# A change to a kernel

A Trainium2 kernel in Tile for eight cores. Each change is traced through the code before it is run; then its result is given, and at the end why.

## The inputs

From the reference program:

~~~python
kernel_name = 'mk_seq_postln_d1_jaxref_r8_73e5c8'
~~~

The reference program's inputs, by name, type and shape, before any split over the cores:

~~~text
L0_attn_x: bfloat16 [2, 1024, 256]
L0_attn_w_dkv: bfloat16 [256, 64]
L0_attn_w_kr: bfloat16 [256, 64]
L0_attn_w_uk: bfloat16 [64, 2048]
L0_attn_w_uv: bfloat16 [64, 2048]
L0_attn_w_dq: bfloat16 [256, 192]
L0_attn_w_qr: bfloat16 [192, 1024]
L0_attn_w_uq: bfloat16 [192, 2048]
L0_attn_w_o: bfloat16 [2048, 256]
L0_ffn_w1: bfloat16 [682, 256]
L0_ffn_w3: bfloat16 [682, 256]
L0_ffn_w2: bfloat16 [256, 682]
~~~

## The kernel

This version passes the check below. Lines that stand in the diff are not repeated here, as marked.

~~~python
import numpy as np
import ml_dtypes
from contextlib import ExitStack
import concourse.bass as bass
import concourse.tile as tile
from concourse import mybir
BF = mybir.dt.bfloat16
HF = mybir.dt.float16
F32 = mybir.dt.float32
ACT = mybir.ActivationFunctionType
ALU = mybir.AluOpType
AX = mybir.AxisListType
S = 1024
D = 256
TOK = 256
HID = 682
HS = 86
# ... lines 18 to 23 stand in the diff
        "L0_attn_x": ("core_a", None, None),
        "L0_attn_w_uq": (None, ALL8),
        "L0_attn_w_uk": (None, ALL8),
        "L0_attn_w_uv": (None, ALL8),
        "L0_attn_w_o": (ALL8, None),
        "L0_ffn_w2": (ALL8, None),
    }
def _tables():
    inv = 1.0 / 10000.0 ** (np.arange(0, 64, 2, dtype=np.float32) / 64.0)
    ang = np.arange(S, dtype=np.float32)[:, None] * inv[None, :].astype(np.float32)
    cc = np.repeat(np.cos(ang).T, 2, axis=0)
    ss = np.repeat(np.sin(ang).T, 2, axis=0)
    ss[0::2] *= -1.0
    full = np.stack([np.concatenate([cc, cc]), np.concatenate([ss, ss])], axis=1)
    keys = np.concatenate([full[0:64, :, 0:512], full[64:128, :, 512:1024]], axis=0)
    return np.ascontiguousarray(full).astype(np.float16), np.ascontiguousarray(keys).astype(np.float16)
def kernel(tc: tile.TileContext, ins: dict, outs: list) -> None:
    nc = tc.nc
    x = ins["L0_attn_x"]
    g = lambda n: ins["L0_attn_" + n]
    f = lambda n: ins["L0_ffn_" + n]
    out = outs[0]
    groups = [list(range(8))]
    full_np, keys_np = _tables()
    table = nc.inline_tensor(full_np, name="rope_tab")
    ktable = nc.inline_tensor(keys_np, name="rope_keys")
    eye_h = nc.inline_tensor(np.eye(128, dtype=np.float16), name="eye_h")
    eye_b = nc.inline_tensor(np.eye(128, dtype=ml_dtypes.bfloat16), name="eye_b")
    mk = np.ones((8, 128), np.float32)
    mk[7, 0:6] = 0.0
    mask_t = nc.inline_tensor(mk, name="mask_t")
# ... lines 55 to 63 stand in the diff
        eyeh = cp.tile([128, 128], HF, name="eyeh")
# ... lines 65 to 103 stand in the diff
        for i, n in enumerate(("w1", "w3")):
            nc.sync.dma_start(out=w13[:, i, :], in_=f(n)[bass.ds(hoff, HS), :])
# ... lines 106 to 136 stand in the diff
        def swap(dst, src, eng):
            d = dst.rearrange("p (i two) -> p i two", two=2)
            v = src.rearrange("p (i two) -> p i two", two=2)
            for b in range(2):
                eng.tensor_copy(d[:, :, b], v[:, :, 1 - b])
        wks = cp.tile([128, 2, 64], BF, name="wks")
# ... lines 143 to 236 stand in the diff
        part_all = cp.tile([128, 8, 3], F32, name="part_all")
# ... lines 238 to 297 stand in the diff
            st = wp.tile([128, 6], F32, name="st")
# ... lines 299 to 377 stand in the diff
~~~

## The check

Each version is built for the chip and then run in the instruction-level simulator with its race detector on. The run must end, and the outputs must be finite and agree with the reference within bounds. A version can fail by a data race, a semaphore race, a deadlock, NaN or inf, wrong values, a read of memory that it has not written, or a refusal by the build. The simulator fills memory that was never written with NaN and refuses most reads of bytes that still belong to an earlier tile. Tile gives a tile its slot at its first write; tiles of one tag take their slots in the order in which the code first writes them, while other ready work may be reordered; a deadlock over slots is found when the kernel is built.

## Change 1, to the kernel above

~~~diff
--- before.py
+++ after.py
@@ -18,6 +18,9 @@
 SHIFT = 60.0
 SCALE = float(1.0 / np.sqrt(np.float32(192.0)))
 EPS = 1e-5
+R_LO = float(np.exp(-80.0))
+R_HI = float(np.exp(60.0))
+BIAS = -SHIFT
 ALL8 = ("core_a", "core_b", "hbm")
 def input_shard_spec():
     return {
@@ -55,9 +58,8 @@
     with ExitStack() as es:
         cp = es.enter_context(tc.sbuf_pool(name="const", bufs=1))
         wp = es.enter_context(tc.sbuf_pool(name="work", bufs=2))
-        ppool = es.enter_context(tc.sbuf_pool(name="pt", bufs=4))
+        ppool = es.enter_context(tc.sbuf_pool(name="pt", bufs=5))
         psS = es.enter_context(tc.psum_pool(name="psS", bufs=2))
-        psA = es.enter_context(tc.psum_pool(name="psA", bufs=1))
         psB = es.enter_context(tc.psum_pool(name="psB", bufs=1))
         xb = [cp.tile([128, 4, 256], BF, name=f"xb{i}") for i in range(2)]
         eyeb = cp.tile([128, 128], BF, name="eyeb")
@@ -65,39 +67,34 @@
         wuqs = cp.tile([128, 2, 256], BF, name="wuqs")
         wuks = cp.tile([64, 256], BF, name="wuks")
         wk = cp.tile([128, 2, 192], BF, name="wk")
-        wdq = cp.tile([128, 2, 256], BF, name="wdq")
+        wdq = cp.tile([128, 2, 192], BF, name="wdq")
         kt = cp.tile([128, 2, 512], HF, name="kt")
         qt = cp.tile([128, 2, TOK], HF, name="qt")
         wqr = cp.tile([128, 1024], BF, name="wqr")
-        wqr2 = cp.tile([128, 1024], BF, name="wqr2")
-        wqr2r = cp.tile([128, 1024], BF, name="wqr2r")
+        wqr2 = cp.tile([64, 1024], BF, name="wqr2")
         wqrs = cp.tile([128, 1024], BF, name="wqrs")
+        wqr2s = cp.tile([64, 1024], BF, name="wqr2s")
         wuvs = cp.tile([64, 256], BF, name="wuvs")
         wos = cp.tile([128, 2, 256], BF, name="wos")
         w13 = cp.tile([HS, 2, 256], BF, name="w13")
         w2s = cp.tile([32, 688], BF, name="w2s")
         xo = cp.tile([128, 2, 256], BF, name="xo")
         mask = cp.tile([128, 1], F32, name="mask")
-        nc.sync.dma_start(out=xb[0][:], in_=x[0, 0:512].rearrange("(t p) d -> p t d", p=128))
-        nc.sync.dma_start(out=xb[1][:], in_=x[0, 512:1024].rearrange("(t p) d -> p t d", p=128))
-        nc.scalar.dma_start(out=eyeb[:], in_=eye_b[:, :])
-        nc.scalar.dma_start(out=wuqs[:, 0, :], in_=g("w_uq")[0:128, :])
-        nc.scalar.dma_start(out=wuqs[0:64, 1, :], in_=g("w_uq")[128:192, :])
-        nc.scalar.dma_start(out=wuqs[64:128, 1, :], in_=g("w_uq")[128:192, :])
-        nc.scalar.dma_start(out=wuks[:], in_=g("w_uk")[:, :])
+        nc.sync.dma_start(out=eyeb[:], in_=eye_b[:, :])
+        nc.scalar.dma_start(out=xb[0][:], in_=x[0, 0:512].rearrange("(t p) d -> p t d", p=128))
+        nc.sync.dma_start(out=wuqs[:, 0, :], in_=g("w_uq")[0:128, :])
+        nc.sync.dma_start(out=wuqs[0:64, 1, :], in_=g("w_uq")[128:192, :])
+        nc.sync.dma_start(out=wuks[:], in_=g("w_uk")[:, :])
+        nc.scalar.dma_start(out=xb[1][:], in_=x[0, 512:1024].rearrange("(t p) d -> p t d", p=128))
+        nc.scalar.dma_start(out=wdq[:], in_=g("w_dq").rearrange("(c p) n -> p c n", p=128))
+        nc.scalar.dma_start(out=wqr[:], in_=g("w_qr")[0:128, :])
         nc.sync.dma_start(out=wk[:, :, 0:64], in_=g("w_kr").rearrange("(c p) n -> p c n", p=128))
         nc.sync.dma_start(out=wk[:, :, 64:128], in_=g("w_dkv").rearrange("(c p) n -> p c n", p=128))
-        nc.scalar.dma_start(out=wdq[:, :, 0:192], in_=g("w_dq").rearrange("(c p) n -> p c n", p=128))
-        nc.sync.dma_start(out=wqr[:], in_=g("w_qr")[0:128, :])
         nc.sync.dma_start(out=kt[:], in_=ktable[:, :, :])
-        nc.sync.dma_start(out=wqr2[0:64, :], in_=g("w_qr")[128:192, :])
-        nc.sync.dma_start(out=wqr2r[64:128, :], in_=g("w_qr")[128:192, :])
         pid = nc.sync.partition_id()
         off = (pid % 4) * TOK
+        nc.sync.dma_start(out=wqr2[:], in_=g("w_qr")[128:192, :])
         nc.sync.dma_start(out=qt[:], in_=table[:, :, bass.ds(off, TOK)])
-        nc.sync.dma_start(out=eyeh[:], in_=eye_h[:, :])
-        nc.sync.dma_start(out=wuvs[:], in_=g("w_uv")[:, :])
-        nc.sync.dma_start(out=wos[:], in_=g("w_o").rearrange("(h p) n -> p h n", p=128))
         hoff = nc.s_assert_within(pid * HS - (pid // 7) * 6, 0, HID - HS,
                                   skip_runtime_bounds_check_because="pid <= 7, and pid // 7 takes the last slice back to HID - HS")
         nc.gpsimd.memset(w2s[:, 602:608], 0.0)
@@ -106,31 +103,50 @@
         nc.sync.dma_start(out=w2s[:, 0:602], in_=f("w2")[:, 0:602])
         nc.sync.dma_start(out=w2s[:, 608:688], in_=f("w2")[:, 602:682])
         nc.sync.dma_start(out=mask[:], in_=mask_t[bass.ds(pid, 1), :].rearrange("a p -> p a"))
+        nc.sync.dma_start(out=wuvs[:], in_=g("w_uv")[:, :])
+        nc.sync.dma_start(out=wos[:], in_=g("w_o").rearrange("(h p) n -> p h n", p=128))
+        nc.sync.dma_start(out=eyeh[:], in_=eye_h[:, :])
         nc.sync.dma_start(out=xo[:], in_=x[0, bass.ds(off, TOK), :].rearrange("(t p) d -> p t d", p=128))
         mhalf = cp.tile([128, 1], F32, name="mhalf")
         nc.gpsimd.memset(mhalf[:], -0.5)
         ones = cp.tile([128, 128], F32, name="ones")
         nc.gpsimd.memset(ones[:], 1.0)
-        nshift = cp.tile([128, 1], F32, name="nshift")
-        nc.gpsimd.memset(nshift[:], -SHIFT)
+        warm = cp.tile([128, 1], F32, name="warm")
+        nc.scalar.activation(warm[:], mhalf[:], ACT.Exp)
         pid_pe = nc.tensor.partition_id()
         off_pe = (pid_pe % 4) * TOK
+        es.enter_context(tc.manual_schedule(engines={mybir.EngineType.PE}))
+        def s_tile(dt=F32):
+            return psS.tile([128, 2, 512], dt, name="ps_s")
+        def bank(tag, shape, dt=F32):
+            return psB.tile(shape, dt, name="ps_" + tag)
         wqk_all = cp.tile([128, 8, 256], HF, name="wqk_all")
         wvo_all = cp.tile([128, 8, 256], HF, name="wvo_all")
         wqk_own = cp.tile([128, 256], HF, name="wqk_own")
-        tT = cp.tile([128, 640], BF, name="tT")
-        p = psA.tile([128, 640], BF, name="ps_a")
+        tT = cp.tile([128, 512], BF, name="tT")
+        xT = cp.tile([128, 2, S], BF, name="xT")
+        def x_t(n):
+            p = s_tile(BF)
+            for c in range(2):
+                for t in range(4):
+                    nc.tensor.transpose(p[:, c, t * 128:(t + 1) * 128], xb[n][:, t, c * 128:(c + 1) * 128], eyeb[:])
+            nc.vector.tensor_copy(xT[:, 0, n * 512:(n + 1) * 512], p[:, 0, :])
+            nc.scalar.copy(xT[:, 1, n * 512:(n + 1) * 512], p[:, 1, :])
+        p = bank("L", [128, 512], BF)
         for h in range(2):
-            for r in range(2):
-                nc.tensor.transpose(p[:, (h * 2 + r) * 128:(h * 2 + r + 1) * 128], wuqs[:, r, h * 128:(h + 1) * 128], eyeb[:])
-            nc.tensor.transpose(p[:, 512 + h * 64:576 + h * 64], wuks[:, h * 128:(h + 1) * 128], eyeb[0:64, 0:64])
+            nc.tensor.transpose(p[:, h * 192:h * 192 + 128], wuqs[:, 0, h * 128:(h + 1) * 128], eyeb[:])
+            nc.tensor.transpose(p[:, h * 192 + 128:h * 192 + 192], wuqs[0:64, 1, h * 128:(h + 1) * 128], eyeb[0:64, 0:64])
+            nc.tensor.transpose(p[:, 384 + h * 64:448 + h * 64], wuks[:, h * 128:(h + 1) * 128], eyeb[0:64, 0:64])
         nc.vector.tensor_copy(tT[:], p[:])
-        p = psB.tile([128, 2, 128], F32, name="ps_l")
-        for r in range(2):
-            for h in range(2):
-                nc.tensor.matmul(p[:, r, (1 - h) * 64:(2 - h) * 64], tT[:, (h * 2 + r) * 128:(h * 2 + r + 1) * 128],
-                                 tT[:, 512 + h * 64:576 + h * 64], start=True, stop=True)
-        nc.vector.tensor_copy(wqk_own[:], p[:].rearrange("p r n -> p (r n)"))
+        x_t(0)
+        p = bank("L", [128, 2, 128])
+        for h in range(2):
+            nc.tensor.matmul(p[:, 0, (1 - h) * 64:(2 - h) * 64], tT[:, h * 192:h * 192 + 128], tT[:, 384 + h * 64:448 + h * 64], start=True, stop=True)
+        for h in range(2):
+            nc.tensor.matmul(p[0:64, 1, (1 - h) * 64:(2 - h) * 64], tT[:, h * 192 + 128:h * 192 + 192], tT[:, 384 + h * 64:448 + h * 64], start=True, stop=True)
+        nc.gpsimd.memset(wqk_own[64:128, 128:256], 0.0)
+        nc.vector.tensor_copy(wqk_own[:, 0:128], p[:, 0, :])
+        nc.vector.tensor_copy(wqk_own[0:64, 128:256], p[0:64, 1, :])
         with tc.collective(replica_groups=groups, shared_outs=[wqk_all[:]], sems=1) as cc:
             inc = cc.remote_dma_broadcast_einops(wqk_all[:], wqk_own[:], remote_sem=cc.sems[0], repeat="R p f -> S p R f")
             cc.wait_inc(cc.sems[0], inc, acquire=[wqk_all[:]])
@@ -143,94 +159,114 @@
         for c in range(2):
             swap(wks[:, c, :], wk[:, c, 0:64], nc.gpsimd)
         nc.gpsimd.tensor_copy(wk[:, :, 128:192], wk[:, :, 64:128])
-        nc.gpsimd.tensor_copy(wdq[:, :, 192:256], wdq[:, :, 128:192])
         for hf in range(2):
             sl = slice(hf * 512, hf * 512 + 512)
             swap(wqrs[:, sl], wqr[:, sl], nc.gpsimd)
-            swap(wqr2[64:128, sl], wqr2r[64:128, sl], nc.gpsimd)
-        xT = cp.tile([128, 2, S], BF, name="xT")
-        for n in range(2):
-            p = psS.tile([128, 2, 512], BF, name="ps_s")
+            swap(wqr2s[:, sl], wqr2[:, sl], nc.gpsimd)
+        x_t(1)
+        cq = cp.tile([128, 2, TOK], HF, name="cq")
+        pc = bank("A", [128, 2, 256])
+        for m, mm in ((0, 128), (1, 64)):
             for c in range(2):
-                for t in range(4):
-                    nc.tensor.transpose(p[:, c, t * 128:(t + 1) * 128], xb[n][:, t, c * 128:(c + 1) * 128], eyeb[:])
-            nc.vector.tensor_copy(xT[:, 0, n * 512:(n + 1) * 512], p[:, 0, :])
-            nc.scalar.copy(xT[:, 1, n * 512:(n + 1) * 512], p[:, 1, :])
-        cq = cp.tile([128, 2, TOK], HF, name="cq")
-        pc = psA.tile([128, 2, 256], F32, name="ps_a")
-        for m in range(2):
-            for c in range(2):
-                nc.tensor.matmul(pc[:, m, :], wdq[:, c, m * 128:(m + 1) * 128], xT[:, c, bass.ds(off_pe, TOK)], start=c == 0, stop=c == 1)
-        nc.vector.tensor_copy(cq[:], pc[:])
+                nc.tensor.matmul(pc[0:mm, m, :], wdq[:, c, m * 128:m * 128 + mm], xT[:, c, bass.ds(off_pe, TOK)], start=c == 0, stop=c == 1)
+        nc.vector.tensor_copy(cq[:, 0, :], pc[:, 0, :])
+        nc.scalar.copy(cq[0:64, 1, :], pc[0:64, 1, :])
         kn = cp.tile([128, S], HF, name="kn")
         kf = cp.tile([128, S], HF, name="kf")
-        pk = psS.tile([128, 2, 512], F32, name="ps_s")
+        pk = s_tile()
         for i, wsrc in enumerate((wk, wks)):
             for c in range(2):
                 for n in range(2):
                     nc.tensor.matmul(pk[n * 64:n * 64 + 64, i, :], wsrc[:, c, 0:64], xT[:, c, n * 512:(n + 1) * 512], start=c == 0, stop=c == 1)
-        pl = psS.tile([128, 2, 512], F32, name="ps_s")
+        ta = wp.tile([128, 2, 512], HF, name="kta")
+        nc.vector.tensor_tensor(out=ta[:], in0=pk[:], in1=kt[:], op=ALU.mult)
+        pl = s_tile()
         for n in range(2):
             for c in range(2):
                 nc.tensor.matmul(pl[:, n, :], wk[:, c, 64:192], xT[:, c, n * 512:(n + 1) * 512], start=c == 0, stop=c == 1)
-        ta = wp.tile([128, 2, 512], HF, name="kta")
-        nc.vector.tensor_tensor(out=ta[:], in0=pk[:], in1=kt[:], op=ALU.mult)
         nc.scalar.copy(kn[64:128, :], pl[64:128].rearrange("p n k -> p (n k)"))
         nc.vector.tensor_tensor(out=kn[0:64, 0:512], in0=ta[0:64, 0], in1=ta[0:64, 1], op=ALU.add)
         nc.vector.tensor_tensor(out=kf[64:128, 512:1024], in0=ta[64:128, 0], in1=ta[64:128, 1], op=ALU.add)
+        nc.scalar.copy(kf[0:64, :], pl[0:64].rearrange("p n k -> p (n k)"))
         nc.vector.tensor_copy(kn[0:64, 512:1024], kf[64:128, 512:1024])
         nc.vector.tensor_copy(kf[64:128, 0:512], kn[0:64, 0:512])
-        nc.scalar.copy(kf[0:64, :], pl[0:64].rearrange("p n k -> p (n k)"))
         v1 = cp.tile([128, 8, 65], HF, name="v1")
         nc.gpsimd.memset(v1[:, :, 64:65], 1.0)
         def values():
-            pv = psB.tile([128, 8, 64], F32, name="ps_l")
+            pv = bank("O", [128, 8, 64])
             for t in range(8):
                 for c in range(2):
                     nc.tensor.matmul(pv[:, t, :], xT[:, c, t * 128:(t + 1) * 128], wk[:, c, 64:128], start=c == 0, stop=c == 1)
             nc.vector.tensor_copy(v1[:, :, 0:64], pv[:])
-        olat = cp.tile([128, 2, 16, 64], HF, name="olat")
-        lsum = cp.tile([128, 2, 16], F32, name="lsum")
-        qs = {}
-        def qprep(j):
-            ab = psA.tile([128, 2, 512], F32, name="ps_a")
+        qh = [cp.tile([128, 2, 2, 2, 128], HF, name=f"qh{m}") for m in range(4)]
+        def rope_q(j, early):
+            m, i = divmod(j, 2)
             sl = slice(j * 128, (j + 1) * 128)
-            nc.tensor.matmul(ab[:, 0, 0:256], wqr[:, sl], cq[:, 0, :], start=True, stop=False)
-            nc.tensor.matmul(ab[:, 1, 0:256], wqrs[:, sl], cq[:, 0, :], start=True, stop=False)
-            nc.tensor.matmul(ab[:, 0, 0:256], wqr2[0:64, sl], cq[0:64, 1, :], start=False, stop=True)
-            nc.tensor.matmul(ab[:, 1, 0:256], wqr2[64:128, sl], cq[64:128, 1, :], start=False, stop=True)
-            pq = psB.tile([128, 256], F32, name="ps_l")
+            if early:
+                ab = s_tile()[:, :, 0:256]
+            else:
+                ab = bank("A", [128, 2, 256])[:]
+            for k, (u, w) in enumerate(((wqr, wqr2), (wqrs, wqr2s))):
+                nc.tensor.matmul(ab[:, k, :], u[:, sl], cq[:, 0, :], start=True, stop=False)
+                nc.tensor.matmul(ab[:, k, :], w[:, sl], cq[0:64, 1, :], start=False, stop=True)
+            tq = wp.tile([128, 2, 256], HF, name="qta")
+            nc.vector.tensor_tensor(out=tq[:], in0=ab, in1=qt[:], op=ALU.mult)
+            for par in range(2):
+                r = slice(par * 64, par * 64 + 64)
+                t = tq[r].rearrange("p k (b q) -> p k b q", b=2)
+                eng = nc.vector if early else nc.gpsimd
+                eng.tensor_tensor(out=qh[m][r, :, par, i, :], in0=t[:, 0], in1=t[:, 1], op=ALU.add)
+        def lat_q(j):
+            m, i = divmod(j, 2)
+            pq = bank("L", [128, 2, 128])
             nc.tensor.matmul(pq[:], wqk_all[:, j, 0:128], cq[:, 0, :], start=True, stop=False)
             nc.tensor.matmul(pq[:], wqk_all[0:64, j, 128:256], cq[0:64, 1, :], start=False, stop=True)
-            tq = wp.tile([128, 2, 256], HF, name="qta")
-            nc.vector.tensor_tensor(out=tq[:], in0=ab[:, :, 0:256], in1=qt[:], op=ALU.mult)
-            q = cp.tile([128, 2, 256], HF, name=f"qh{j}")
-            nc.gpsimd.tensor_tensor(out=q[0:64, 0, :], in0=tq[0:64, 0, :], in1=tq[0:64, 1, :], op=ALU.add)
-            nc.gpsimd.tensor_tensor(out=q[64:128, 1, :], in0=tq[64:128, 0, :], in1=tq[64:128, 1, :], op=ALU.add)
-            nc.vector.tensor_copy(q[64:128, 0, :], pq[64:128, :])
-            nc.vector.tensor_copy(q[0:64, 1, :], pq[0:64, :])
-            qs[j] = q
-        pts = {}
-        def scores(h, b):
-            q = qs[h // 2]
-            k = kn if h % 2 == 0 else kf
-            pt = ppool.tile([128, 8, 128], BF, name="ptile")
-            ps = psS.tile([128, 8, 128], F32, name="ps_s")
-            for kb in range(8):
-                nc.tensor.matmul(ps[:, kb, :], k[:, kb * 128:(kb + 1) * 128], q[:, h % 2, b * 128:(b + 1) * 128], start=True, stop=True)
-            nc.scalar.activation(pt[:], ps[:], ACT.Exp, bias=nshift[:], scale=SCALE)
-            pts[h] = pt
-        def pvmm(j, b):
-            po = psB.tile([128, 2, 65], F32, name="ps_o")
+            nc.vector.tensor_copy(qh[m][64:128, :, 0, i, :], pq[64:128])
+            nc.vector.tensor_copy(qh[m][0:64, :, 1, i, :], pq[0:64])
+        olat = [[cp.tile([128, 2, 2, 64], HF, name=f"olat{b}{m}") for m in range(4)] for b in range(2)]
+        rsum = cp.tile([128, 2, 4, 2, 2], F32, name="rsum")
+        pts, pos, accs, oTs = {}, {}, {}, {}
+        def chunk(i):
+            return i // 16, (i // 4) % 4, (i // 2) % 2, i % 2
+        def scores(i):
+            b, m, par, kh = chunk(i)
+            k = kf if par else kn
+            ps = psS.tile([128, 4, 256], F32, name="ps_s")
+            for kb in range(4):
+                kk = (kh * 4 + kb) * 128
+                nc.tensor.matmul(ps[:, kb, :], k[:, kk:kk + 128], qh[m][:, b, par, :, :].rearrange("p i q -> p (i q)"), start=True, stop=True)
+            pt = ppool.tile([128, 4, 2, 128], BF, name="ptile")
+            nc.scalar.activation(pt[:].rearrange("p k i q -> p k (i q)"), ps[:], ACT.Exp, bias=BIAS, scale=SCALE)
+            pts[i] = pt
+        def normalize(po, b, m, par):
+            l = rsum[:, b, m, par, :]
+            nc.vector.reciprocal(l, po[:, :, 64])
+            nc.vector.tensor_tensor(out=olat[b][m][:, :, par, :], in0=po[:, :, 0:64], in1=l.unsqueeze(2).to_broadcast([128, 2, 64]), op=ALU.mult)
+        def pv(i):
+            b, m, par, kh = chunk(i)
+            if kh == 0:
+                pos[0] = bank("O", [128, 2, 65])
+            po = pos[0]
+            pt = pts.pop(i)
+            for u in range(2):
+                for kb in range(4):
+                    nc.tensor.matmul(po[:, u, :], pt[:, kb, u, :], v1[:, kh * 4 + kb, :], start=kh == 0 and kb == 0 and u == 0, stop=kh == 1 and kb == 3 and u == 1)
+            if kh == 1:
+                normalize(po, b, m, par)
+        def o_t(b, m, tag):
+            p = bank(tag, [128, 2, 128], HF)
             for i in range(2):
-                pt = pts.pop(2 * j + i)
-                for kb in range(8):
-                    nc.tensor.matmul(po[:, i, :], pt[:, kb, :], v1[:, kb, :], start=kb == 0, stop=kb == 7)
-            nc.vector.tensor_copy(lsum[:, b, 2 * j:2 * j + 2], po[:, :, 64])
-            rc = wp.tile([128, 2], F32, name="rc")
-            nc.vector.reciprocal(rc[:], lsum[:, b, 2 * j:2 * j + 2])
-            nc.vector.tensor_tensor(out=olat[:, b, 2 * j:2 * j + 2, :], in0=po[:, :, 0:64],
-                                    in1=rc[:].unsqueeze(2).to_broadcast([128, 2, 64]), op=ALU.mult)
+                nc.tensor.transpose(p[:, i, :], olat[b][m][:, i].rearrange("p h l -> p (h l)"), eyeh[:])
+            oT = wp.tile([128, 2, 128], HF, name="oT")
+            nc.vector.tensor_copy(oT[:], p[:])
+            oTs[b, m] = oT
+        def proj(b, m):
+            if m == 0:
+                accs[b] = bank("C", [128, 256])
+                nc.tensor.matmul(accs[b][:], eyeb[:], xo[:, b, :], start=True, stop=False)
+            oT = oTs.pop((b, m))
+            for i in range(2):
+                nc.tensor.matmul(accs[b][:], oT[:, i, :], wvo_all[:, 2 * m + i, :], start=False, stop=m == 3 and i == 1)
         sc = cp.tile([128, 8], F32, name="sc")
         neg = cp.tile([128, 3], F32, name="neg")
         part = cp.tile([128, 3], F32, name="part")
@@ -238,60 +274,63 @@
         ffn_own = cp.tile([128, 536], BF, name="ffn_own")
         ffn_all = cp.tile([128, 8, 536], BF, name="ffn_all")
         w13T = cp.tile([128, 4, 688], BF, name="w13T")
-        def prep_wvo():
-            wuvT = cp.tile([128, 128], BF, name="wuvT")
-            p = psB.tile([128, 128], BF, name="ps_o")
+        wuvT = cp.tile([128, 128], BF, name="wuvT")
+        wvo_own = cp.tile([128, 256], HF, name="wvo_own")
+        q13 = cp.tile([HS, 2, 256], BF, name="q13")
+        q2 = cp.tile([32, 688], BF, name="q2")
+        def gather(dst, src):
+            with tc.collective(replica_groups=groups, shared_outs=[dst[:]], sems=1) as cc:
+                inc = cc.remote_dma_broadcast_einops(dst[:], src[:], remote_sem=cc.sems[0], repeat="R p f -> S p R f")
+                cc.wait_inc(cc.sems[0], inc, acquire=[dst[:]])
+        def abs_sums():
+            nc.gpsimd.memset(part[:], 0.0)
+            ab = wp.tile([128, 688], BF, name="abscr")
+            for i in range(2):
+                nc.scalar.activation(ab[0:HS, 0:256], w13[:, i, :], ACT.Abs, accum_out=part[0:HS, i:i + 1])
+            nc.scalar.activation(ab[0:32, :], w2s[:], ACT.Abs, accum_out=part[0:32, 2:3])
+            nc.vector.tensor_scalar(out=part[:, 0:2], in0=part[:, 0:2], scalar1=mask[:, 0:1], scalar2=None, op0=ALU.mult)
+            gather(part_all, part)
+        def wvo_a():
+            p = bank("L", [128, 128], BF)
             for h in range(2):
                 nc.tensor.transpose(p[:, h * 64:h * 64 + 64], wuvs[:, h * 128:(h + 1) * 128], eyeb[0:64, 0:64])
             nc.vector.tensor_copy(wuvT[:], p[:])
-            p = psB.tile([128, 256], F32, name="ps_o")
+        def wvo_b():
+            p = bank("L", [128, 256])
             for h in range(2):
                 nc.tensor.matmul(p[h * 64:h * 64 + 64, :], wuvT[:, h * 64:h * 64 + 64], wos[:, h, :], start=True, stop=True)
-            wvo_own = cp.tile([128, 256], HF, name="wvo_own")
             nc.vector.tensor_copy(wvo_own[:], p[:])
-            nc.gpsimd.memset(part[:], 0.0)
-            with nc.allow_low_precision(reason="fp32 sums"):
-                for i in range(2):
-                    nc.vector.tensor_reduce(part[0:HS, i:i + 1], w13[:, i, :], axis=AX.X, op=ALU.add, apply_absolute_value=True)
-                nc.vector.tensor_reduce(part[0:32, 2:3], w2s[:], axis=AX.X, op=ALU.add, apply_absolute_value=True)
-            nc.vector.tensor_scalar(out=part[:, 0:2], in0=part[:, 0:2], scalar1=mask[:, 0:1], scalar2=None, op0=ALU.mult)
-            with tc.collective(replica_groups=groups, shared_outs=[wvo_all[:], part_all[:]], sems=1) as cc:
-                inc = cc.remote_dma_broadcast_einops(wvo_all[:], wvo_own[:], remote_sem=cc.sems[0], repeat="R p f -> S p R f")
-                inc += cc.remote_dma_broadcast_einops(part_all[:], part[:], remote_sem=cc.sems[0], repeat="R p f -> S p R f")
-                cc.wait_inc(cc.sems[0], inc, acquire=[wvo_all[:], part_all[:]])
-        def prep_ffn():
+            gather(wvo_all, wvo_own)
+        def scales():
             tot = wp.tile([128, 3], F32, name="tot")
             nc.vector.tensor_reduce(tot[:], part_all[:].rearrange("p r k -> p k r"), axis=AX.X, op=ALU.add)
-            p3 = psB.tile([128, 3], F32, name="ps_o")
+            p3 = bank("L", [128, 3])
             nc.tensor.matmul(p3[:], ones[:], tot[:], start=True, stop=True)
             nc.vector.tensor_scalar(out=sc[:, 0:3], in0=p3[:], scalar1=1.0 / (HID * D), scalar2=None, op0=ALU.mult)
             nc.vector.tensor_scalar(out=sc[:, 3:6], in0=sc[:, 0:3], scalar1=0.5, scalar2=None, op0=ALU.mult)
             nc.vector.tensor_scalar(out=neg[:], in0=sc[:, 0:3], scalar1=-0.5, scalar2=None, op0=ALU.mult)
             nc.vector.tensor_tensor(out=sc[:, 6:7], in0=sc[:, 0:1], in1=sc[:, 1:2], op=ALU.mult)
             nc.vector.tensor_tensor(out=sc[:, 6:7], in0=sc[:, 6:7], in1=sc[:, 5:6], op=ALU.mult)
-            q13 = cp.tile([HS, 2, 256], BF, name="q13")
-            q2 = cp.tile([32, 688], BF, name="q2")
             for i, (src, dst, n) in enumerate(((w13[:, 0, :], q13[:, 0, :], HS), (w13[:, 1, :], q13[:, 1, :], HS), (w2s[:], q2[:], 32))):
                 lo = wp.tile([128, 688], BF, name="lo")
                 m = src.shape[1]
                 nc.vector.tensor_scalar(out=lo[0:n, 0:m], in0=src, scalar1=neg[0:n, i:i + 1], scalar2=None, op0=ALU.is_lt)
-                nc.vector.tensor_scalar(out=dst, in0=src, scalar1=sc[0:n, 3 + i:4 + i], scalar2=None, op0=ALU.is_gt)
-                nc.vector.tensor_tensor(out=dst, in0=dst, in1=lo[0:n, 0:m], op=ALU.subtract)
-            p = psB.tile([128, 4, HS], BF, name="ps_o")
+                nc.vector.scalar_tensor_tensor(out=dst, in0=src, scalar=sc[0:n, 3 + i:4 + i], in1=lo[0:n, 0:m], op0=ALU.is_gt, op1=ALU.subtract)
+        def ffn_a():
+            p = bank("L", [128, 4, HS], BF)
             for i in range(2):
                 for c in range(2):
                     nc.tensor.transpose(p[:, c * 2 + i, :], q13[:, i, c * 128:(c + 1) * 128], eyeb[0:HS, 0:HS])
             nc.vector.tensor_copy(ffn_own[:, 0:344], p[:].rearrange("p a b -> p (a b)"))
-            p = psB.tile([128, 6, 32], BF, name="ps_o")
+        def ffn_b():
+            p = bank("L", [128, 6, 32], BF)
             for k in range(6):
                 m = min(128, 688 - k * 128)
                 nc.tensor.transpose(p[0:m, k, :], q2[:, k * 128:k * 128 + m], eyeb[0:32, 0:32])
             nc.gpsimd.memset(ffn_own[:, 504:536], 0.0)
             nc.vector.tensor_copy(ffn_own[:, 344:504], p[:, 0:5, :].rearrange("p a b -> p (a b)"))
             nc.vector.tensor_copy(ffn_own[0:48, 504:536], p[0:48, 5, :])
-            with tc.collective(replica_groups=groups, shared_outs=[ffn_all[:]], sems=1) as cc:
-                inc = cc.remote_dma_broadcast_einops(ffn_all[:], ffn_own[:], remote_sem=cc.sems[0], repeat="R p f -> S p R f")
-                cc.wait_inc(cc.sems[0], inc, acquire=[ffn_all[:]])
+            gather(ffn_all, ffn_own)
             for a in range(4):
                 nc.gpsimd.tensor_copy(w13T[:, a, :].rearrange("p (r h) -> p r h", r=8), ffn_all[:, :, a * HS:(a + 1) * HS])
         def layernorm(dst, src):
@@ -299,79 +338,93 @@
             mv = wp.tile([128, 2], F32, name="mv")
             nc.vector.bn_stats(st[:], src)
             nc.vector.bn_aggr(mv[:], st[:])
+            rs = wp.tile([128, 1], F32, name="rs")
             ve = wp.tile([128, 1], F32, name="ve")
             nc.vector.tensor_scalar(out=ve[:], in0=mv[:, 1:2], scalar1=EPS, scalar2=None, op0=ALU.add)
-            rs = wp.tile([128, 1], F32, name="rs")
             nc.gpsimd.tensor_tensor(out=rs[:], in0=ve[:], in1=mhalf[:, 0:1], op=ALU.pow)
             nc.vector.tensor_scalar(out=dst, in0=src, scalar1=mv[:, 0:1], scalar2=rs[:], op0=ALU.subtract, op1=ALU.mult)
-        every = [cp.tile([128, 8, 256], BF, name=f"every{b}") for b in range(2)]
-        def tail(b):
-            oT = wp.tile([128, 8, 128], HF, name="oT")
-            p = psA.tile([128, 8, 128], HF, name="ps_a")
-            for j in range(8):
-                nc.tensor.transpose(p[:, j, :], olat[:, b, 2 * j:2 * j + 2, :].rearrange("p h l -> p (h l)"), eyeh[:])
-            nc.vector.tensor_copy(oT[:], p[:])
-            p = psA.tile([128, 256], F32, name="ps_a")
-            for j in range(8):
-                nc.tensor.matmul(p[:], oT[:, j, :], wvo_all[:, j, :], start=j == 0, stop=j == 7)
-            xa = wp.tile([128, 256], F32, name="xa")
-            nc.vector.tensor_tensor(out=xa[:], in0=p[:], in1=xo[:, b, :], op=ALU.add)
-            x1 = wp.tile([128, 256], F32, name="x1")
-            layernorm(x1[:], xa[:])
+        every = [cp.tile([128, 8, 256], BF, name="every0"), cp.tile([128, 8, 272], BF, name="every1")]
+        y = [cp.tile([128, 256], BF, name="y0"), cp.tile([128, 272], BF, name="y1")]
+        nc.gpsimd.memset(y[1][:, 256:272], 1.0)
+        st8 = {}
+        def t_norm(b):
             x1h = wp.tile([128, 256], HF, name="x1h")
-            nc.vector.tensor_copy(x1h[:], x1[:])
+            layernorm(x1h[:], accs[b][:])
+            st8[b, "x1h"] = x1h
+        def t_tr(b):
             x1T = wp.tile([128, 2, 128], HF, name="x1T")
-            p = psB.tile([128, 2, 128], HF, name="ps_l")
+            p = bank("L", [128, 2, 128], HF)
             for c in range(2):
-                nc.tensor.transpose(p[:, c, :], x1h[:, c * 128:(c + 1) * 128], eyeh[:])
+                nc.tensor.transpose(p[:, c, :], st8[b, "x1h"][:, c * 128:(c + 1) * 128], eyeh[:])
             nc.vector.tensor_copy(x1T[:], p[:])
-            gT = wp.tile([128, 6, 128], BF, name="gT")
-            th = wp.tile([128, 6, 128], F32, name="th")
-            for half in range(2):
-                p = psA.tile([128, 2, 512], F32, name="ps_a")
-                for kk in range(3):
-                    k = half * 3 + kk
-                    m = min(128, 688 - k * 128)
-                    for i in range(2):
-                        for c in range(2):
-                            nc.tensor.matmul(p[0:m, i, kk * 128:(kk + 1) * 128], w13T[:, c * 2 + i, k * 128:k * 128 + m], x1T[:, c, :], start=c == 0, stop=c == 1)
-                for (lo, hi, m) in ((0, 3, 128),) if half == 0 else ((0, 2, 128), (2, 3, 48)):
-                    hs = slice(half * 3 + lo, half * 3 + hi)
-                    h1 = p[0:m, 0, lo * 128:hi * 128].rearrange("p (k t) -> p k t", t=128)
-                    h3 = p[0:m, 1, lo * 128:hi * 128].rearrange("p (k t) -> p k t", t=128)
-                    nc.scalar.activation(th[0:m, hs, :], h1, ACT.Tanh, scale=sc[0:m, 3:4])
-                    nc.vector.scalar_tensor_tensor(out=th[0:m, hs, :], in0=th[0:m, hs, :], scalar=1.0, in1=h1, op0=ALU.add, op1=ALU.mult)
-                    nc.vector.tensor_tensor(out=gT[0:m, hs, :], in0=th[0:m, hs, :], in1=h3, op=ALU.mult)
-            p = psB.tile([128, 256], F32, name="ps_l")
+            st8[b, "x1T"] = x1T
+            st8[b, "gT"] = wp.tile([128, 6, 128], BF, name="gT")
+        def t_up(b, n, wide):
+            x1T, gT = st8[b, "x1T"], st8[b, "gT"]
+            p = s_tile()[:, :, 0:256] if wide else bank("A", [128, 2, 256])[:]
+            for kk in range(2):
+                k = n * 2 + kk
+                m = min(128, 688 - k * 128)
+                for i in range(2):
+                    for c in range(2):
+                        nc.tensor.matmul(p[0:m, i, kk * 128:(kk + 1) * 128], w13T[:, c * 2 + i, k * 128:k * 128 + m], x1T[:, c, :], start=c == 0, stop=c == 1)
+            th = wp.tile([128, 2, 128], F32, name="th")
+            for (lo, hi, m) in ((0, 2, 128),) if n < 2 else ((0, 1, 128), (1, 2, 48)):
+                h1 = p[0:m, 0, lo * 128:hi * 128].rearrange("p (k t) -> p k t", t=128)
+                h3 = p[0:m, 1, lo * 128:hi * 128].rearrange("p (k t) -> p k t", t=128)
+                nc.scalar.activation(th[0:m, lo:hi, :], h1, ACT.Tanh, scale=sc[0:m, 3:4])
+                nc.vector.scalar_tensor_tensor(out=th[0:m, lo:hi, :], in0=th[0:m, lo:hi, :], scalar=1.0, in1=h1, op0=ALU.add, op1=ALU.mult)
+                nc.vector.scalar_tensor_tensor(out=gT[0:m, 2 * n + lo:2 * n + hi, :], in0=th[0:m, lo:hi, :], scalar=sc[0:m, 6:7], in1=h3, op0=ALU.mult, op1=ALU.mult)
+        def t_down(b):
+            gT = st8[b, "gT"]
+            p = bank("L", [128, 256])
+            nc.tensor.matmul(p[:], eyeh[:], st8[b, "x1h"][:], start=True, stop=False)
             for k in range(6):
                 m = min(128, 688 - k * 128)
-                nc.tensor.matmul(p[:], gT[0:m, k, :], ffn_all[0:m, :, 344 + k * 32:376 + k * 32], start=k == 0, stop=k == 5)
-            xa = wp.tile([128, 256], F32, name="xa")
-            nc.vector.scalar_tensor_tensor(out=xa[:], in0=p[:], scalar=sc[:, 6:7], in1=x1[:], op0=ALU.mult, op1=ALU.add)
-            y = cp.tile([128, 256], BF, name=f"y{b}")
-            layernorm(y[:], xa[:])
-            with tc.collective(replica_groups=groups, shared_outs=[every[b][:]], sems=1) as cc:
-                inc = cc.remote_dma_broadcast_einops(every[b][:], y[:], remote_sem=cc.sems[0], repeat="R p f -> S p R f")
-                cc.wait_inc(cc.sems[0], inc, acquire=[every[b][:]])
-            nc.sync.dma_start(out=out[:, :, :].flatten_outer_dims().rearrange("(r b p) n -> b p r n", r=8, b=2)[b], in_=every[b][:])
-        qprep(0)
+                nc.tensor.matmul(p[:], gT[0:m, k, :], ffn_all[0:m, :, 344 + k * 32:376 + k * 32], start=False, stop=k == 5)
+            layernorm(y[b][:, 0:256], p[:])
+        def flags():
+            ok = wp.tile([128, 16, 2], F32, name="ok")
+            l = rsum[:].rearrange("p b m h i -> p (b m h i)")
+            o = ok[:].rearrange("p a b -> p (a b)")
+            nc.vector.tensor_scalar(out=o, in0=l, scalar1=R_LO, scalar2=None, op0=ALU.is_ge)
+            nc.vector.scalar_tensor_tensor(out=o, in0=l, scalar=R_HI, in1=o, op0=ALU.is_le, op1=ALU.mult)
+            with nc.allow_low_precision(reason="0 or 1"):
+                nc.vector.tensor_reduce(y[1][:, 256:257], o, axis=AX.X, op=ALU.min)
+        def send(b):
+            gather(every[b], y[b])
+            nc.sync.dma_start(out=out[:, :, :].flatten_outer_dims().rearrange("(r b p) n -> b p r n", r=8, b=2)[b], in_=every[b][:, :, 0:256])
+        rope_q(0, True)
         values()
-        for j in range(8):
-            scores(2 * j, 0)
-            if j + 1 < 8:
-                qprep(j + 1)
-            scores(2 * j + 1, 0)
-            if j > 0:
-                pvmm(j - 1, 0)
-            if j == 2:
-                prep_wvo()
-            if j == 4:
-                prep_ffn()
-        for j in range(8):
-            scores(2 * j, 1)
-            scores(2 * j + 1, 1)
-            pvmm((j - 1) % 8, 0 if j == 0 else 1)
-            if j == 1:
-                tail(0)
-        pvmm(7, 1)
-        tail(1)
+        rope_q(1, True)
+        rope_q(2, True)
+        rope_q(3, True)
+        for j in range(4):
+            lat_q(j)
+        scores(0)
+        scores(1)
+        abs_sums()
+        fill = {
+            0: [(rope_q, 4, False)], 1: [(lat_q, 4)], 2: [(rope_q, 5, False)], 3: [(lat_q, 5), (wvo_a,)],
+            4: [(rope_q, 6, False)], 5: [(lat_q, 6), (wvo_b,)], 6: [(rope_q, 7, False)], 7: [(lat_q, 7)],
+            8: [(scales,)], 9: [(o_t, 0, 0, "A")], 10: [(ffn_a,)], 11: [(o_t, 0, 1, "A"), (ffn_b,)], 12: [(proj, 0, 0)],
+            13: [(o_t, 0, 2, "A"), (proj, 0, 1)], 15: [(proj, 0, 2)],
+            17: [(o_t, 0, 3, "A")], 18: [(proj, 0, 3), (t_norm, 0)], 20: [(o_t, 1, 0, "A")], 21: [(t_tr, 0)],
+            22: [(t_up, 0, 0, False)], 23: [(proj, 1, 0)], 24: [(t_up, 0, 1, False), (o_t, 1, 1, "L")],
+            25: [(proj, 1, 1)], 26: [(t_up, 0, 2, False)], 28: [(t_down, 0)], 29: [(o_t, 1, 2, "A"), (send, 0)], 30: [(proj, 1, 2)],
+        }
+        for i in range(32):
+            if i + 2 < 32:
+                scores(i + 2)
+            for fn, *a in fill.get(i, ()):
+                fn(*a)
+            pv(i)
+        o_t(1, 3, "A")
+        proj(1, 3)
+        t_norm(1)
+        t_tr(1)
+        for n in range(3):
+            t_up(1, n, True)
+        flags()
+        t_down(1)
+        send(1)
~~~

### Trace

1. The diff, hunk by hunk.
 - Constants `R_LO`, `R_HI` and `BIAS` (-60.0) are new.
 - Pools: `pt` goes to 5 buffers and `psA` goes away.
 - Loads: `wdq` is 192 wide, `wqr2`/`wqr2s` have 64 partitions, `wqr2r` is gone, and DMAs move between queues.
 - Setup: `nshift` is gone, `warm` is new, PE gets `manual_schedule`, and PSUM tags become `ps_s`, `L`, `A`, `O`, `C`.
 - Weights: the `tT` and `wqk_own` layouts change, and `x_t` is a new helper.
 - Attention: `rope_q`/`lat_q` fill `qh[m]`; chunks are (b, m, par, kh); `pv` accumulates two heads in one bank.
 - FFN and tail: sums move to ScalarE Abs, the collective is split in two, residuals go through identity matmuls, `flags` is added, and a `fill` table orders the work.

2. PSUM space. `ps_s` is 2·512·4 = 4096 bytes, two banks, times 2 buffers = 4 banks. `A` is 2·256·4 = 2048, `O` is at most 8·64·4 = 2048, and `L` and `C` at most 1024 each, so one bank per tag. The total is 8 of 8.

3. Are the narrowed weights fully written where read? `wuqs[0:64, 1, :]` is the only second part loaded, and its transpose reads `wuqs[0:64, 1, ...]` with `eyeb[0:64, 0:64]`. `tT` columns are 0..383 for w_uq (h·192, 128 + 64) and 384..511 for w_uk; all 512 are transposed, so `tensor_copy(tT[:], p[:])` reads written bytes. In `wqk_own` the quarter [64:128, 128:256] is memset and the rest copied; the broadcast finds no hole.

4. `cq[64:128, 1, :]` is never written. Its readers are `cq[:, 0, :]` and `cq[0:64, 1, :]` in `rope_q` and `lat_q`, the second beside a 64-partition weight. `pc` is likewise read only on [0:64] for m = 1. VectorE and ScalarE both read bank A there; Tile orders two engines on one bank of a tensor.

5. Accumulation groups. In `rope_q`, k = 0 runs start then stop before k = 1 starts, so bank A's second `start` clears bits of a finished group. The old interleaving would have been wrong in one bank, but it is replaced. `lat_q` has one group over 256 columns.

6. Does `pv` add to stale sums? Only (kh 0, kb 0, u 0) has `start`. It writes columns 0..64 on all 128 partitions. The Trainium skill's PSUM page says that `first_mm` clears the bits of the whole 2 KiB bank on the quadrants written. So u = 1, kb = 0 finds clear bits on columns 65..129 and overwrites; kb 1..3 and kh = 1 add. No second `start` comes before `normalize`, and no fill uses tag `O`.

7. Bank C. `proj(0, 0)` at trip 12 starts with `eyeb` times `xo`; `proj(0, 1..3)` add at 13, 15 and 18. `t_norm(0)` reads at 18, and `accs[1]` first writes at 23. The groups do not overlap.

8. Can the fixed PE order wait on something later? Trip 0: `scores(2)` takes the `ps_s` slot of chunk 0, freed by exp(0), which needs only earlier matmuls. Trip 6 runs `scores(8)`, which needs m = 2: ropes 4, 5 at trips 0, 2 and lats at 1, 3. Trip 10 runs `scores(12)`, m = 3: j = 6, 7 done by trip 7. `olat[0][0]` is complete after `pv(3)` and read at 9; m = 1 after `pv(7)`, read at 11; m = 2 after `pv(11)`, read at 13; m = 3 after `pv(15)`, read at 17. For b = 1 the ends are 19, 23, 27, 31 and the reads 20, 24, 29 and after the loop. Every PE wait points backwards.

9. Slots of `oT`, two buffers: (0,0) at 9, (0,1) at 11, and (0,2) at 13 reuses the first after `proj(0, 0)` at 12. At 24 (1,1) is alloted after `proj(1, 0)` at 23. `x1h`, `x1T` and `gT` have two buffers for two values of b. At most three `ptile` are live at once, i to i+2, against 5 slots.

10. Head order. `qh` is [b, par, i, q], so the moving operand is 256 contiguous columns (i q), and `pt[:, kb, u, :]` picks head pair j = 2m + u. `olat[b][m][:, :, par, :]` receives u, and `o_t` flattens (par, latent) for each i, paired with `wvo_all[:, 2 * m + i, :]`. Even parity uses `kn` with rope on 0:64 and latent on 64:128; odd uses `kf` mirrored. That is the old pairing.

11. FFN. The factor `sc[:, 6:7]` moves from the output into `gT`, and x1 enters by `eyeh` times `x1h`; the sum is the same apart from fp16 rounding of x1. Each `scalar_tensor_tensor` there has one PSUM tensor. For n = 2 block 5 uses 48 rows in write and read. `scales` keeps lt and gt thresholds as before.

12. `abs_sums`: `part` is memset, then ScalarE accumulators fill fp32 columns and the mask clears core 7's six rows. `w2s` columns 602:608 are memset. The split gathers each have one semaphore and one `wait_inc` for their own increment, so increments do not mix in the printed lines.

13. `flags`: 2·4·2·2 = 32 entries of `rsum`, all written by 32 chunks (16 `normalize` calls). The bf16 min sits under `allow_low_precision`. `y[1][:, 256:272]` is memset first, and only 0:256 reaches `out`.

14. Is a float `bias=BIAS` legal with Exp? The Trainium skill's ScalarE page lists scale and bias as immediates or [128,1] pointers. Hardware permits it; whether the builder accepts -60.0 without a registered constant is not visible in the printed lines, and neither is the handling of `manual_schedule`. This stays a residual build risk.

15. Weighing. No certain fault appears. The riskiest new access is u = 1's start-less matmul in bank `O`, closed by `start=kh == 0 and kb == 0 and u == 0` clearing the whole bank. The likeliest failure otherwise would be a build refusal at the immediate bias. The forecast is a pass.

Verdict before the run: it passes the check (chance of passing: 70 in 100).

### Result

The version passed the check.

## Why change 1 passed

A near version read memory that it had not written, or went out of bounds:

~~~text
concourse.bass_interp.WorkerFailure: Worker process crashed during simulation: 1 (exit code 1), 2 (exit code 1), 3 (exit code 1), 4 (exit code 1), 5 (exit code 1), 6 (exit code 1), 7 (exit code 1), 8 (exit code 1)
Worker 1 raised RuntimeError: Attempt to read data for sbuf tensor y1_287 (id: 67) accessed memory that's partially uninitialized
(The other workers' errors are in this exception's `raised`, and on stderr.)
~~~

From that version to this one:

~~~diff
--- before.py
+++ after.py
@@ -344,6 +344,7 @@
             nc.gpsimd.tensor_tensor(out=rs[:], in0=ve[:], in1=mhalf[:, 0:1], op=ALU.pow)
             nc.vector.tensor_scalar(out=dst, in0=src, scalar1=mv[:, 0:1], scalar2=rs[:], op0=ALU.subtract, op1=ALU.mult)
-        every = [cp.tile([128, 8, 256], BF, name="every0"), cp.tile([128, 8, 264], BF, name="every1")]
-        y = [cp.tile([128, 256], BF, name="y0"), cp.tile([128, 264], BF, name="y1")]
+        every = [cp.tile([128, 8, 256], BF, name="every0"), cp.tile([128, 8, 272], BF, name="every1")]
+        y = [cp.tile([128, 256], BF, name="y0"), cp.tile([128, 272], BF, name="y1")]
+        nc.gpsimd.memset(y[1][:, 256:272], 1.0)
         st8 = {}
         def t_norm(b):
~~~

The place that could most easily have broken is the widened second-half output tile. `y[1]` is 272 columns wide: `layernorm(y[b][:, 0:256], p[:])` fills 0:256, and `flags` writes only `y[1][:, 256:257]`. Yet `gather(every[b], y[b])` broadcasts `src[:]`, the whole tile, so columns 257:272 are read by the send although no computation produces them.

`nc.gpsimd.memset(y[1][:, 256:272], 1.0)` writes all sixteen before the flag column is overwritten and before the send.

The near version had 264 columns and no memset, so columns 257:264 were never written. Its message, "Attempt to read data for sbuf tensor y1_287 ... partially uninitialized", names that tile; the reader is the broadcast in `send(1)`, the only printed read of that tile. The deciding rule is the checker's, shown by the message: a read by such a broadcast of bytes never written stops the run, even though `every[b][:, :, 0:256]` keeps the padding out of `out`. Two things differ, the width and the memset. The width alone would leave 257:272 unwritten, so the memset is what cures it; that separation was not run.

In the start-less `pv` matmuls, one `start` clears the bank's bits, so the second head overwrites, as the PSUM page states.

On a chip. No chip run of this version is shown, and a pass in the simulator leaves that open.

The trace in hindsight. Step 13 decided it: it names the memset and that only 0:256 reaches `out`, though it does not say that the send reads all 272 columns, and step 15 ranks bank `O` as the riskiest access instead.

Step 9 is right in "At most three `ptile` are live at once, i to i+2": `scores(0)`, `scores(1)` and `scores(2)` precede `pv(0)`, and trips 1 to 29 each add one tile before `pv(i)` releases one.

The pass settles step 14's doubt for the build and simulator: the float bias and `manual_schedule` were accepted. Step 14 rested on builder behaviour not printed.

To carry over. When a change pads a tile that a broadcast sends whole, check that every padding column is written before the send, even if the receiver drops those columns.
